# A change to a kernel

A Trainium2 kernel in Tile for eight cores. Each change is traced through the code before it is run; then its result is given, and at the end why.

## The inputs

From the reference program:

~~~python
kernel_name = 'mk_recurrent_d1_jaxref_r8_e7a584'
_drawn_inputs = setup_float32
def setup_float32(seed: int=0):
    np.random.seed(seed)
    _w = jnp.asarray
    def _L0_attn_setup():
        import jax, jax.numpy as jnp
        import numpy as np
        DIM = 512
        N_HEADS = 32
        HEAD_DIM = DIM // N_HEADS
        key = jax.random.key(0)
        k0, k1, k2, k3, k4 = jax.random.split(key, 5)
        B, T = (2, 256)
        x = jax.random.normal(k0, (B, T, DIM), dtype=jnp.float32)
        s = 1.0 / np.sqrt(DIM)
        wq = jax.random.normal(k1, (DIM, DIM), dtype=jnp.float32) * s
        wk = jax.random.normal(k2, (DIM, HEAD_DIM), dtype=jnp.float32) * s
        wv = jax.random.normal(k3, (DIM, HEAD_DIM), dtype=jnp.float32) * s
        wo = jax.random.normal(k4, (DIM, DIM), dtype=jnp.float32) * s
        return {'x': x, 'wq': wq, 'wk': wk, 'wv': wv, 'wo': wo}
    _L0_attn_in = _L0_attn_setup()
    def _L0_ffn_setup():
        import jax, jax.numpy as jnp
        import numpy as np
        THRESHOLD = 3.0
        def _ste_quant_rows(a):
            scale = jnp.max(jnp.abs(a), axis=-1, keepdims=True) / 127.0
            scale = jnp.maximum(scale, 1e-08)
            q = jnp.clip(jnp.round(a / scale), -127.0, 127.0) * scale
            return a + jax.lax.stop_gradient(q - a)
        def _linear8bit(x, W, b):
            col_max = jnp.max(jnp.abs(x), axis=tuple(range(x.ndim - 1)))
            outlier = col_max > THRESHOLD
            x_in = jnp.where(outlier, 0.0, x)
            x_out = jnp.where(outlier, x, 0.0)
            y = _ste_quant_rows(x_in) @ _ste_quant_rows(W).T
            y = y + x_out @ W.T + b
            return y
        key = jax.random.key(0)
        k1, k2, k3, k4, k5 = jax.random.split(key, 5)
        dim1, dim2 = (512, 2048)
        x = jax.random.normal(k1, (4, 256, dim1), dtype=jnp.float32)
        W1 = jax.random.normal(k2, (dim2, dim1), dtype=jnp.float32) * 0.02
        b1 = jax.random.normal(k3, (dim2,), dtype=jnp.float32) * 0.01
        W2 = jax.random.normal(k4, (dim1, dim2), dtype=jnp.float32) * 0.02
        b2 = jax.random.normal(k5, (dim1,), dtype=jnp.float32) * 0.01
        return {'x': x, 'W1': W1, 'b1': b1, 'W2': W2, 'b2': b2}
    _L0_ffn_in = _L0_ffn_setup()
    _d = {'L0_attn_x': _L0_attn_in['x'], 'L0_attn_wq': _L0_attn_in['wq'], 'L0_attn_wk': _L0_attn_in['wk'], 'L0_attn_wv': _L0_attn_in['wv'], 'L0_attn_wo': _L0_attn_in['wo'], 'L0_ffn_W1': _L0_ffn_in['W1'], 'L0_ffn_b1': _L0_ffn_in['b1'], 'L0_ffn_W2': _L0_ffn_in['W2'], 'L0_ffn_b2': _L0_ffn_in['b2']}
    _x0 = _d['L0_attn_x']
    _d['L0_attn_x'] = jax.random.normal(jax.random.fold_in(jax.random.key(0), 1), (4, 512, 512), dtype=_x0.dtype)
    del _x0
    return _d
def setup_float32(seed=0):
    import zlib
    import numpy as np
    out = dict(_drawn_inputs(seed))
    spreads = {}
    factors = {'L0_ffn_b1': 64.0, 'L0_ffn_b2': 62.185}
    for name, (base, spread) in spreads.items():
        noise = np.random.default_rng([zlib.crc32(name.encode()), seed]).standard_normal(out[name].shape)
        drawn = base * np.exp(spread * noise) if base else spread * noise
        out[name] = jnp.asarray(drawn.astype(out[name].dtype))
    for name, factor in factors.items():
        out[name] = (out[name] * factor).astype(out[name].dtype)
    return out
def setup_inputs():
    return {k: jnp.asarray(v).astype(jnp.bfloat16) for k, v in setup_float32(0).items()}
~~~

## The kernel

This version passes the check below. Parts that the changes do not touch are left out, as marked.

~~~python
from concourse import mybir
import concourse.bass as bass
from concourse.libnrt import ArmIdentity
from concourse.replica_groups import get_cc_xor_peer_info
ACT = mybir.ActivationFunctionType
OP = mybir.AluOpType
AX = mybir.AxisListType
BF = mybir.dt.bfloat16
F32 = mybir.dt.float32
I16 = mybir.dt.int16
MAGIC = 12582912.0
G8 = [list(range(8))]
# ... lines 13 to 21 left out
def kernel(tc, ins, outs):
# ... lines 23 to 32 left out
    out_d = outs[0][:, :, :]
    pid = nc.partition_id()
    par = pid % 2
    E = mybir.EngineType
    with (
# ... lines 38 to 40 left out
        tc.sbuf_pool(name="prob", bufs=8) as pp,
        tc.psum_pool(name="psS", bufs=2) as psS,
        tc.psum_pool(name="psO", bufs=1) as psO,
        tc.psum_pool(name="psM", bufs=2) as psM,
    ):
        xsrc = x_d.rearrange("o (h j s) c -> (o j) h s c", h=2, s=2)
        xt = wp.tile([128, 2, 2, 512], BF, name="xt")
        for h in range(2):
            nc.sync.dma_start(out=xt[:, h], in_=xsrc[:, h])
# ... lines 50 to 59 left out
        b1row = cp.tile([128, 2048], BF, name="b1row")
        wo = wp.tile([128, 4, 512], BF, name="wo")
        b2bc = cp.tile([128, 512], BF, name="b2bc")
        cm1 = wp.tile([128, 4], F32, name="cm1")
        cm1a = wp.tile([128, 8, 4], F32, name="cm1a")
        cm2 = wp.tile([128, 16], F32, name="cm2")
        cm2a = wp.tile([128, 8, 16], F32, name="cm2a")
        w1s = [wp.tile([128, 4, 128], BF, name=f"w1s{i}") for i in range(2)]
        w1a = [wp.tile([128, 8, 4, 128], BF, name=f"w1a{i}") for i in range(2)]
        w2s = wp.tile([128, 64, 16], BF, name="w2s")
        w2a = wp.tile([128, 8, 64, 16], BF, name="w2a")
        oa = [wp.tile([128, 8, 512], BF, name=f"oa{i}") for i in range(2)]
        shared = [cm1a[:], cm2a[:], w1a[0][:], w1a[1][:], w2a[:], oa[0][:], oa[1][:]]
# ... lines 73 to 75 left out
        ):
            def gather(i, dst, src, pat):
                inc = cc.remote_dma_broadcast_einops(dst, src, remote_sem=cc.sems[i], repeat=pat)
                cc.wait_inc(cc.sems[i], inc, acquire=[dst])
            eps = cp.tile([128, 1], F32, name="eps")
            nc.vector.memset(eps[:], 1e-5)
# ... lines 82 to 85 left out
            nc.vector.memset(b1row[:].bitcast(F32), 0.0)
            zz = cp.tile([128, 512], BF, name="zz")
            nc.gpsimd.memset(zz[:].bitcast(F32), 0.0)
            pwarm = psS.tile([128, 512], F32, name="pwarm", tag="s")
            def keep_warm(n):
                for _ in range(n):
                    nc.tensor.matmul(pwarm[:], lhsT=zz[:, 0:128], rhs=zz[:], start=True, stop=True)
            nc.sync.dma_start(out=b1row[0:1, :], in_=b1_d[None, :])
            nc.sync.dma_start(out=wo[:], in_=wo_d.rearrange("(t p) d -> p t d", p=128))
            nc.sync.dma_start(out=b2bc[:], in_=b2_d[None, :].to_broadcast([128, 512]))
            warm = cp.tile([128, 1], F32, name="warm")
            nc.scalar.activation(warm[:], eps[:], ACT.Sqrt)
# ... lines 98 to 103 left out
            vz = wp.tile([128, 4, 48], BF, name="vz")
            nc.vector.memset(vz[:], 0.0)
# ... lines 106 to 108 left out
            nc.vector.tensor_scalar(out=nidb[:], in0=idf[:], scalar1=-1.0, scalar2=None, op0=OP.mult)
# ... lines 110 to 115 left out
                                        base=par_v - 1, pattern=[[1, 64]], channel_multiplier=-1)
            mk = cp.tile([128, 64], BF, name="mk")
            onesb = cp.tile([128, 256], BF, name="onesb")
            nc.gpsimd.memset(onesb[:], 1.0)
            oz = cp.tile([128, 64], BF, name="oz")
            nc.gpsimd.memset(oz[:], 0.0)
            nc.gpsimd.memset(oz[:, 31:32], 1.0)
            oz0 = cp.tile([128, 32], BF, name="oz0")
            nc.gpsimd.memset(oz0[:], 1.0)
            nc.gpsimd.memset(oz0[:, 1:8], 0.0)
            wqp = wp.tile([128, 4, 8, 4, 32], BF, name="wqp")
            nc.gpsimd.memset(wqp[:].bitcast(F32), 0.0)
            sel = cp.tile([128, 4, 4, 2, 16], BF, name="sel")
            xn = wp.tile([128, 2, 2, 512], BF, name="xn")
            xT = wp.tile([128, 4, 4, 2, 64], BF, name="xT")
            def own(ct):
                return xT[:, ct, :, 0, :]
            tps = {}
            def tokens(s, h):
                return xt[:, h, bass.ds(par if s == 0 else 1 - par, 1), :].rearrange("p s c -> p (s c)")
            def stats(s, h, mv):
                st = wp.tile([128, 6], F32, name=f"st{s}{h}")
                nc.vector.bn_stats(out=st[:], in_=tokens(s, h))
                nc.vector.bn_aggr(out=mv, in_=st[:])
            def transposes(s, h):
                tp = psM.tile([128, 4, 128], BF, name="tp", tag="m")
                tps[s, h] = tp
                for ct in range(4):
                    nc.tensor.transpose(tp[:, ct], xn[:, s, h, ct * 128:(ct + 1) * 128], idb[:])
            def untranspose(s, h):
                nc.scalar.copy(xT[:, :, 2 * h:2 * h + 2, s, :], tps[s, h][:].rearrange("p c (b j) -> p c b j", b=2))
            def row_scale(mx, n, tag):
                sc = wp.tile([n, mx.shape[1]], F32, name=f"sc{tag}")
                iv = wp.tile([n, mx.shape[1]], F32, name=f"iv{tag}")
                nc.vector.tensor_scalar(out=sc[:], in0=mx, scalar1=1.0 / 127.0, scalar2=1e-8, op0=OP.mult, op1=OP.max)
                nc.vector.reciprocal(iv[:], sc[:])
                return sc, iv
            def quant(eng, dst, src, sc, iv, tag, width):
                y = wp.tile([128, width], F32, name=f"y{tag}", tag=f"y{width}")
                eng.tensor_scalar(out=y[:], in0=src, scalar1=iv, scalar2=MAGIC, op0=OP.mult, op1=OP.add)
                eng.tensor_scalar(out=dst, in0=y[:], scalar1=-MAGIC, scalar2=sc, op0=OP.add, op1=OP.mult)
            w1T = wp.tile([128, 2, 4, 128], BF, name="w1T")
            mxw1 = [wp.tile([128, 1], F32, name=f"mxw1{t}") for t in range(2)]
            mv0 = [wp.tile([128, 2], F32, name=f"mv0{h}") for h in range(2)]
            rs0 = [wp.tile([128, 1], F32, name=f"rs0{h}") for h in range(2)]
            q1 = wp.tile([128, 2, 512], BF, name="q1")
            yw1 = wp.tile([128, 2, 512], F32, name="yw1", tag="y4")
            kT = wp.tile([128, 4, 128], BF, name="kT")
            qT = wp.tile([128, 8, 256], BF, name="qT")
            def w1_max(t):
                nc.vector.tensor_reduce(out=mxw1[t][:], in_=w1[:, t], op=OP.max, axis=AX.X, apply_absolute_value=True)
            def normalise(h):
                nc.vector.reciprocal(rs0[h][:], rs0[h][:])
                nc.vector.tensor_scalar(out=xn[:, 0, h], in0=tokens(0, h), scalar1=mv0[h][:, 0:1], scalar2=rs0[h][:],
                                        op0=OP.subtract, op1=OP.mult)
            def w1_transposes(t):
                tp = psO.tile([128, 4, 128], BF, name="tpw", tag="od"[t])
                for ct in range(4):
                    nc.tensor.transpose(tp[:, ct], w1[:, t, ct * 128:(ct + 1) * 128], idb[:])
                return tp
            def w1_delta(t):
                pd = psO.tile([128, 4, 128], F32, name="pd", tag="od"[t])
                for ct in range(4):
                    c = slice(ct * 128, (ct + 1) * 128)
                    nc.tensor.matmul(pd[:, ct], lhsT=q1[:, t, c], rhs=idb[:], start=True, stop=False)
                    nc.tensor.matmul(pd[:, ct], lhsT=w1[:, t, c], rhs=nidb[:], start=False, stop=True)
                return pd
            def round1(eng, dst, src, iv):
                eng.tensor_scalar(out=dst, in0=src, scalar1=iv, scalar2=MAGIC, op0=OP.mult, op1=OP.add)
            def round2(eng, dst, src, sc):
                eng.tensor_scalar(out=dst, in0=src, scalar1=-MAGIC, scalar2=sc, op0=OP.add, op1=OP.mult)
            def q_weights(ct, e):
                src = wq[:, ct].rearrange("p (n e d) -> p n e d", e=2, d=16)[:, :, e]
                (nc.scalar.copy if e else nc.gpsimd.tensor_copy)(
                    wqp[:, ct, 4 * e:4 * e + 4, :, 0:16].rearrange("p g i d -> p (g i) d"), src)
            def q_group(g2, copy):
                pq = psM.tile([128, 2, 256], F32, name="pq", tag="m")
                for k in range(2):
                    for ct in range(4):
                        nc.tensor.matmul(pq[:, k], lhsT=wqp[:, ct, 4 * k + g2].rearrange("p i d -> p (i d)"),
# ... lines 196 to 225 stand in the diff
            for ct in range(4):
                q_weights(ct, 1)
            nc.scalar.copy(w1T[:, 1], tpw[1][:])
            pd1a = w1_delta(0)
            mv1 = wp.tile([128, 2, 2], F32, name="mv1")
            rs1 = wp.tile([128, 2], F32, name="rs1")
            nm1 = wp.tile([128, 2], F32, name="nm1")
            for h in range(2):
                stats(1, h, mv1[:, h])
            nc.vector.tensor_scalar(out=rs1[:], in0=mv1[:, :, 1], scalar1=1e-5, scalar2=None, op0=OP.add)
            nc.gpsimd.tensor_tensor(rs1[:], rs1[:], mhalf[:], op=OP.pow)
            q_group(0, nc.scalar.copy)
            def masks(cma, n, tag):
                cg = wp.tile([128, n], F32, name=f"cg{tag}")
                non = wp.tile([128, n], F32, name=f"non{tag}")
                keep = wp.tile([128, n], I16, name=f"keep{tag}")
                nc.vector.tensor_reduce(out=cg[:], in_=cma[:].rearrange("p r f -> p f r"), op=OP.max, axis=AX.X)
                nc.vector.tensor_scalar(out=non[:], in0=cg[:], scalar1=3.0, scalar2=None, op0=OP.is_le)
                nc.vector.tensor_scalar(out=keep[:], in0=cg[:], scalar1=3.0, scalar2=32767.0, op0=OP.is_le, op1=OP.mult)
                return cg, non, keep
            def tokens_max(m, tag):
                tp = psM.tile([128, 2, 128], BF, name="tp", tag="m")
                mx = wp.tile([128, 2], F32, name=f"mx{tag}")
                for t in range(2):
# ... lines 250 to 290 stand in the diff
                                 rhs=xT[:, ct].rearrange("p b s j -> p (b s j)"), start=ct == 0, stop=ct == 3)
            nc.scalar.copy(kT[:].rearrange("p b k -> p (b k)"), pk[:])
            pdx = [psS.tile([128, 2, 256], F32, name="pdx0", tag="s"), psM.tile([128, 2, 256], F32, name="pdx1", tag="m")]
            for h in range(2):
                for ct in range(4):
                    c = slice(ct * 128, (ct + 1) * 128)
# ... lines 297 to 303 stand in the diff
                nc.vector.scalar_tensor_tensor(out=xq[:, ct].rearrange("p (a b) -> p a b", a=4),
                                               in0=pdx[0][:, ct].rearrange("p (a b) -> p a b", a=4),
# ... lines 306 to 311 stand in the diff
            gather(2, w1a[1][:], w1s[1][:], "R p a b -> S p R a b")
            nc.vector.tensor_copy(mk[:], mk2[:, bass.ds(par, 1), :].rearrange("p s q -> p (s q)"))
            pv = psM.tile([128, 4, 16], F32, name="pv", tag="m")
            for kb in range(4):
# ... lines 316 to 330 stand in the diff
                                        apply_absolute_value=True)
            nc.gpsimd.memset(sel[:], 0.0)
            for G in range(4):
# ... lines 334 to 418 stand in the diff
                    next(steps, None)
            mxw2 = wp.tile([128, 1], F32, name="mxw2")
            q2 = wp.tile([128, 1024], BF, name="q2")
            w2T = wp.tile([128, 64, 16], BF, name="w2T")
            q2T = wp.tile([128, 64, 16], BF, name="q2T")
            mrow = wp.tile([1, 64], F32, name="mrow")
            mrow2 = wp.tile([1, 64, 2], F32, name="mrow2")
            w2x = {}
# ... lines 427 to 472 stand in the diff
            nc.vector.tensor_tensor(w2s[:], q2T[:], non2b[:].unsqueeze(1).to_broadcast([128, 64, 16]), op=OP.mult)
            nc.vector.tensor_tensor(w2s[:], w2s[:], w2T[:], op=OP.add)
            gather(4, w2a[:], w2s[:], "R p a b -> S p R a b")
            up2 = wp.tile([128, 16], F32, name="up2")
            nc.vector.tensor_scalar(out=up2[:], in0=non2[:], scalar1=1.0 - 2.0 ** 24, scalar2=2.0 ** 24, op0=OP.mult, op1=OP.add)
            hS = wp.tile([128, 16, 256], BF, name="hS")
            m2 = wp.tile([128, 16, 256], BF, name="m2", tag="m2")
            for i in range(16):
                if i % 2:
                    nc.scalar.mul(hS[:, i], hT[:, i], up2[:, i:i + 1])
                else:
                    nc.gpsimd.tensor_scalar(out=hS[:, i], in0=hT[:, i], scalar1=up2[:, i:i + 1], scalar2=0.0,
                                            op0=OP.mult, op1=OP.add)
                nc.vector.tensor_scalar(out=m2[:, i].bitcast(I16), in0=hT[:, i].bitcast(I16), scalar1=keep2[:, i:i + 1],
# ... lines 487 to 493 stand in the diff
            bc = psM.tile([128, 256], F32, name="bc", tag="m")
# ... lines 495 to 501 stand in the diff
            def h_scale(n):
                t, i = zs[n]
                zh[n] = ap.tile([128, 4, 128], F32, name="zh", tag="zh")
                c = slice(t * 128, (t + 1) * 128)
                nc.vector.tensor_tensor(zh[n][:], hS[:, i:i + 4, c], bc[:, c].unsqueeze(1).to_broadcast([128, 4, 128]), op=OP.mult)
            def h_round(n):
                t, i = zs[n]
                nc.vector.tensor_scalar(out=hq[:, t, i:i + 4], in0=zh[n][:], scalar1=MAGIC, scalar2=MAGIC,
                                        op0=OP.add, op1=OP.subtract)
            def ffn2(t, i):
                if i == 0:
                    py.append(psM.tile([128, 512], F32, name=f"py{t}", tag="m"))
                for k in range(i, i + 4):
                    nc.tensor.matmul(py[t][:], lhsT=hq[:, t, k], rhs=w2a[:, :, :, k], start=k == 0, stop=k == 15)
            zs = [(t, i) for t in range(2) for i in range(0, 16, 4)]
            h_scale(0)
            for n in range(8):
# ... lines 519 to 545 stand in the diff
                        to = get_cc_xor_peer_info(arm.logical, r, node_id_4=arm.node_id_4)
                        cc.remote_dma(oa[t][:, r], oa[t][:, 0], remote_sem=cc.sems[5 + t], pid=to.peer_pid,
                                      routing_id=to.peer_routing_id, dma_engine_mask=to.peer_dma_mask)
                    else:
                        cc.wait_inc(cc.sems[5 + t], arrivals(arm), acquire=[oa[t][:]])
# ... lines 551 to 553 stand in the diff
~~~

## The check

Each version is built for the chip and then run in the instruction-level simulator with its race detector on. The run must end, and the outputs must be finite and agree with the reference within bounds. A version can fail by a data race, a semaphore race, a deadlock, NaN or inf, wrong values, a read of memory that it has not written, or a refusal by the build. The simulator fills memory that was never written with NaN and refuses most reads of bytes that still belong to an earlier tile. Tile gives a tile its slot at its first write; tiles of one tag take their slots in the order in which the code first writes them, while other ready work may be reordered; a deadlock over slots is found when the kernel is built. The race detector takes semaphore waits and drains, with what follows from them, as order. Queue order serves between TensorE's matmuls and transposes, except in the row-tile case below; on another engine it does not order a compute instruction's write after an earlier compute instruction's read, whatever the distance. It also counts as data races, when nothing orders them, two engines on one PSUM bank and 32-partition quadrant, reads included; two matmuls from different row tiles of one tiling mode into one bank and quadrant; and two Pool instructions in which different Q7 cores both read or both write the same 16 partitions, the cores being counted from each operand's start partition. A wait on an engine's compute instruction covers its earlier compute instructions. Most reads of SBUF or PSUM bytes last written under another tensor's name are refused, padding included.

## Change 1, to the kernel above

~~~diff
--- before.py
+++ after.py
@@ -196,30 +196,29 @@
                                          rhs=own(ct), start=ct == 0, stop=ct == 3)
                 copy(qT[:, g2:g2 + 5:4], pq[:])
             keep_warm(6)
-            stats(0, 0, mv0[0][:])
-            nc.scalar.activation(rs0[0][:], mv0[0][:, 1:2], ACT.Sqrt, bias=eps[:])
-            normalise(0)
-            transposes(0, 0)
-            stats(0, 1, mv0[1][:])
-            nc.scalar.activation(rs0[1][:], mv0[1][:, 1:2], ACT.Sqrt, bias=eps[:])
-            nc.scalar.activation(warm[:], rs0[1][:], ACT.Exp, scale=0.0)
-            keep_warm(5)
+            for h in range(2):
+                stats(0, h, mv0[h][:])
+                nc.scalar.activation(rs0[h][:], mv0[h][:, 1:2], ACT.Sqrt, bias=eps[:])
+            nc.scalar.activation(warm[:], eps[:], ACT.Exp)
+            for h in range(2):
+                normalise(h)
+                transposes(0, h)
+                keep_warm(2)
             tpw = [w1_transposes(0)]
-            w1_max(0)
-            normalise(1)
-            transposes(0, 1)
             tpw.append(w1_transposes(1))
             cmh = wp.tile([128, 2, 4], F32, name="cmh")
             nc.vector.tensor_reduce(out=cmh[:, 0], in_=tps[0, 0][:], op=OP.max, axis=AX.X, apply_absolute_value=True)
             untranspose(0, 0)
-            scw10, ivw10 = row_scale(mxw1[0][:], 128, "w10")
             nc.vector.tensor_reduce(out=cmh[:, 1], in_=tps[0, 1][:], op=OP.max, axis=AX.X, apply_absolute_value=True)
             untranspose(0, 1)
             nc.vector.tensor_tensor(cm1[:], cmh[:, 0], cmh[:, 1], op=OP.max)
-            for ct in range(3):
-                q_weights(ct, 0)
+            q_weights(0, 0)
+            q_weights(1, 0)
+            gather(0, cm1a[:], cm1[:], "R p f -> S p R f")
+            w1_max(0)
+            scw10, ivw10 = row_scale(mxw1[0][:], 128, "w10")
+            q_weights(2, 0)
             round1(nc.gpsimd, yw1[:, 0], w1[:, 0], ivw10[:])
-            gather(0, cm1a[:], cm1[:], "R p f -> S p R f")
             round2(nc.gpsimd, q1[:, 0], yw1[:, 0], scw10[:])
             q_weights(3, 0)
             nc.scalar.copy(w1T[:, 0], tpw[0][:])
@@ -250,41 +249,41 @@
                     nc.tensor.transpose(tp[:, t], m[:, t * 128:(t + 1) * 128], idb[:])
                 return tp, mx
             _, non1, keep1 = masks(cm1a, 4, "1")
-            for ct in range(4):
-                nc.vector.scalar_tensor_tensor(out=w1s[0][:, ct], in0=pd1a[:, ct], scalar=non1[:, ct:ct + 1],
-                                               in1=w1T[:, 0, ct], op0=OP.mult, op1=OP.add)
-            gather(1, w1a[0][:], w1s[0][:], "R p a b -> S p R a b")
-            nc.vector.scalar_tensor_tensor(out=nm1[:], in0=mv1[:, :, 0], scalar=-1.0, in1=rs1[:], op0=OP.mult, op1=OP.mult)
             m1 = wp.tile([128, 4, 256], BF, name="m1")
             for ct in range(4):
                 nc.vector.tensor_scalar(out=m1[:, ct].rearrange("p (a b) -> p a b", a=4).bitcast(I16),
                                         in0=own(ct).bitcast(I16), scalar1=keep1[:, ct:ct + 1],
                                         scalar2=None, op0=OP.bitwise_and)
+            nc.vector.scalar_tensor_tensor(out=nm1[:], in0=mv1[:, :, 0], scalar=-1.0, in1=rs1[:], op0=OP.mult, op1=OP.mult)
+            for k in (2, 1):
+                nc.vector.tensor_tensor(m1[:, 0:k], m1[:, 0:k], m1[:, k:2 * k], op=OP.max)
+            tpx, mxx = tokens_max(m1[:, 0], "x")
+            for ct in range(4):
+                nc.vector.scalar_tensor_tensor(out=w1s[0][:, ct], in0=pd1a[:, ct], scalar=non1[:, ct:ct + 1],
+                                               in1=w1T[:, 0, ct], op0=OP.mult, op1=OP.add)
+            gather(1, w1a[0][:], w1s[0][:], "R p a b -> S p R a b")
             nc.scalar.activation(xn[:, 1, 0], tokens(1, 0), ACT.Identity, scale=rs1[:, 0:1], bias=nm1[:, 0:1])
             nc.gpsimd.tensor_scalar(out=xn[:, 1, 1], in0=tokens(1, 1), scalar1=rs1[:, 1:2], scalar2=nm1[:, 1:2],
                                     op0=OP.mult, op1=OP.add)
             for ct in range(4):
                 nc.gpsimd.tensor_copy(wkp[:, ct, :, 0:16], wk[:, ct].unsqueeze(1).to_broadcast([128, 4, 16]))
-            for k in (2, 1):
-                nc.vector.tensor_tensor(m1[:, 0:k], m1[:, 0:k], m1[:, k:2 * k], op=OP.max)
+            nc.vector.tensor_reduce(out=mxx[:], in_=tpx[:], op=OP.max, axis=AX.X)
             q_group(1, nc.scalar.copy)
             for h in range(2):
                 transposes(1, h)
                 untranspose(1, h)
-            tpx, mxx = tokens_max(m1[:, 0], "x")
+            sc1, iv1 = row_scale(mxx[:], 128, "x")
+            qx = wp.tile([128, 2, 512], BF, name="qx")
+            yx = [wp.tile([128, 512], F32, name=f"yx{h}") for h in range(2)]
+            xq = wp.tile([128, 4, 256], BF, name="xq")
+            for h in range(2):
+                round1(nc.vector, yx[h][:], xn[:, 0, h], iv1[:, h:h + 1])
+            for h in range(2):
+                round2(nc.vector, qx[:, h], yx[h][:], sc1[:, h:h + 1])
             w1_max(1)
-            nc.vector.tensor_reduce(out=mxx[:], in_=tpx[:], op=OP.max, axis=AX.X)
-            sc1, iv1 = row_scale(mxx[:], 128, "x")
             scw11, ivw11 = row_scale(mxw1[1][:], 128, "w11")
             round1(nc.gpsimd, yw1[:, 1], w1[:, 1], ivw11[:])
             round2(nc.gpsimd, q1[:, 1], yw1[:, 1], scw11[:])
-            qx = wp.tile([128, 2, 512], BF, name="qx")
-            yx = [wp.tile([128, 512], F32, name=f"yx{h}") for h in range(2)]
-            xq = wp.tile([128, 4, 256], BF, name="xq")
-            for h in range(2):
-                round1(nc.vector, yx[h][:], xn[:, 0, h], iv1[:, h:h + 1])
-            for h in range(2):
-                round2(nc.vector, qx[:, h], yx[h][:], sc1[:, h:h + 1])
             pk = psM.tile([128, 512], F32, name="pk", tag="m")
             for ct in range(4):
                 nc.tensor.matmul(pk[:], lhsT=wkp[:, ct].rearrange("p i d -> p (i d)"),
@@ -297,7 +296,6 @@
                     o = pdx[ct // 2][:, ct % 2, h * 128:(h + 1) * 128]
                     nc.tensor.matmul(o, lhsT=qx[:, h, c], rhs=idb[:], start=True, stop=False)
                     nc.tensor.matmul(o, lhsT=xn[:, 0, h, c], rhs=nidb[:], start=False, stop=True)
-            pd1b = w1_delta(1)
             dx = wp.tile([128, 2, 256], BF, name="dx")
             for ct in range(2):
                 nc.scalar.mul(dx[:, ct], pdx[1][:, ct], non1[:, 2 + ct:3 + ct])
@@ -306,6 +304,7 @@
                                                scalar=non1[:, ct:ct + 1], in1=own(ct), op0=OP.mult, op1=OP.add)
             nc.vector.tensor_tensor(xq[:, 2:4].rearrange("p c (a b) -> p c a b", a=4),
                                     dx[:].rearrange("p c (a b) -> p c a b", a=4), xT[:, 2:4, :, 0, :], op=OP.add)
+            pd1b = w1_delta(1)
             for ct in range(4):
                 nc.vector.scalar_tensor_tensor(out=w1s[1][:, ct], in0=pd1b[:, ct], scalar=non1[:, ct:ct + 1],
                                                in1=w1T[:, 1, ct], op0=OP.mult, op1=OP.add)
@@ -316,15 +315,25 @@
                 for ct in range(4):
                     nc.tensor.matmul(pv[:, kb], lhsT=xT[:, ct, kb].rearrange("p s j -> p (s j)"), rhs=wv[:, ct],
                                      start=ct == 0, stop=ct == 3)
+            nc.scalar.copy(vz[:, :, 16:32], pv[:])
+            q_group(2, nc.scalar.copy)
+            q_group(3, nc.scalar.copy)
             hT = wp.tile([128, 16, 256], BF, name="hT")
+            phs = {}
+            def ffn1_bias(t, rp):
+                n = t * 4 + rp
+                pool, tag = {2: (psO, "o"), 3: (psO, "d")}.get(n, (psM, "m"))
+                ph = phs[t, rp] = pool.tile([128, 2, 256], F32, name="ph", tag=tag)
+                for k in range(2):
+                    f0 = (rp * 2 + k) * 256 + t * 128
+                    nc.tensor.matmul(ph[:, k], lhsT=b1row[:, f0:f0 + 128], rhs=onesb[:], start=k == 0, stop=False,
+                                     skip_group_check=True)
             def ffn1(t, rp):
-                ph = psM.tile([128, 2, 256], F32, name="ph", tag="m")
+                ph = phs[t, rp]
                 for k in range(2):
-                    r = rp * 2 + k
-                    f0 = r * 256 + t * 128
-                    nc.tensor.matmul(ph[:, k], lhsT=b1row[:, f0:f0 + 128], rhs=onesb[:], start=True, stop=False)
                     for ct in range(4):
-                        nc.tensor.matmul(ph[:, k], lhsT=w1a[t][:, r, ct], rhs=xq[:, ct], start=False, stop=ct == 3)
+                        nc.tensor.matmul(ph[:, k], lhsT=w1a[t][:, rp * 2 + k, ct], rhs=xq[:, ct], start=False,
+                                         stop=k == 1 and ct == 3, skip_group_check=True)
                 i0 = rp * 4 + t
                 (nc.vector.tensor_copy if rp % 2 else nc.scalar.copy)(hT[:, i0:i0 + 3:2], ph[:])
                 nc.vector.tensor_reduce(out=cm2[:, i0:i0 + 3:2], in_=ph[:], op=OP.max, axis=AX.X,
@@ -334,85 +343,79 @@
                 nc.gpsimd.affine_select(out=sel[:, G], in_=sel[:, G], compare_op=OP.not_equal, fill=1.0, base=-G,
                                         pattern=[[-32, 4], [-4, 2], [0, 16]], channel_multiplier=1)
             aT = wp.tile([128, 4, 256], BF, name="aT")
-            offA = (0, 256)
-            offB = (0, 128)
+            first = ((0, 64), (0, 0, 0, 64))
+            start = ((0, 128), (0, 128, 256, 384))
+            nums, dens, probs = {}, {}, {}
+            def score(half, G, e, u, kT, qT):
+                es = (0, 1) if half == 0 else (e,)
+                w = 192 if half == 0 else 448
+                s_ = psS.tile([128, 2, 512], F32, name="s", tag="s")
+                p = probs[half, G, e, u] = pp.tile([128, 2, len(es), w], BF, name="p", tag=f"p{half}")
+                for n, e_ in enumerate(es):
+                    for kb in range(len(first[half])):
+                        f, c = first[half][kb], n * w + start[half][kb]
+                        for v in range(2):
+                            r0 = 32 * (2 * u + v)
+                            nc.tensor.matmul(s_[:, v, c:c + 128 - f], lhsT=kT[r0:r0 + 17, kb],
+                                             rhs=qT[r0:r0 + 17, e_ * 4 + G, 128 * half + f:128 * half + 128],
+                                             start=True, stop=True, tile_position=(r0, 0))
+                nc.scalar.activation(p[:].rearrange("p v e n -> p v (e n)"), s_[:, :, 0:len(es) * w], ACT.Exp, scale=0.25)
+                for n in range(len(es)):
+                    d = p[:, :, n].rearrange("p v (x q) -> p v x q", q=64)
+                    d = d[:, :, 0:3:2, :] if half == 0 else d[:, :, 4:7:2, :]
+                    nc.gpsimd.tensor_tensor(d, d, mk[:].unsqueeze(1).unsqueeze(1).to_broadcast([128, 2, 2, 64]), op=OP.mult)
+            def values(half, G, es):
+                if G == 0 and 0 in es:
+                    nums[half] = psO.tile([128, 4, 128], F32, name="num", tag="o")
+                    dens[half] = psO.tile([128, 128], F32, name="den", tag="d")
+                num, den, nkb = nums[half], dens[half], len(first[half])
+                for nd in range(2):
+                    for e in es:
+                        g = e * 4 + G
+                        for kb in range(nkb):
+                            f, c = first[half][kb], start[half][kb]
+                            for i in range(4):
+                                u, v = divmod(i, 2)
+                                if half == 0:
+                                    rhs = probs[0, G, 0, u][:, v, e, c:c + 128 - f]
+                                else:
+                                    rhs = probs[1, G, e, u][:, v, 0, c:c + 128 - f]
+                                beg, end = G == 0 and e == 0 and kb == 0, G == 3 and e == 1 and kb == nkb - 1
+                                if nd == 0:
+                                    o, lhs = num[32 * i:32 * i + 32, G, f:128], vz[:, kb, 16 - 16 * e:48 - 16 * e]
+                                else:
+                                    o, lhs = den[32 * i:32 * i + 32, f:128], oz[:, 31 - g:63 - g] if g else oz0[:]
+                                nc.tensor.matmul(o, lhsT=lhs, rhs=rhs, start=beg, stop=end, skip_group_check=True,
+                                                 tile_position=(0, 32 * i))
+            def heads(half):
+                rd = ap.tile([128, 128], BF, name="rd", tag="rd")
+                ns = ap.tile([128, 4, 128], F32, name="ns", tag="ns")
+                nc.scalar.copy(ns[:], nums[half][:])
+                with nc.allow_low_precision("softmax weights are bf16"):
+                    nc.vector.reciprocal(rd[:], dens[half][:])
+                pb = psS.tile([128, 4, 128], F32, name="pb", tag="s")
+                for G in range(4):
+                    nc.tensor.matmul(pb[:, G], lhsT=sel[:, G].rearrange("p i e d -> p (i e d)"), rhs=rd[:],
+                                     start=True, stop=True)
+                nc.vector.tensor_tensor(aT[:, :, 128 * half:128 * half + 128], ns[:], pb[:], op=OP.mult)
             def attention(kT, qT):
-                ns = wp.tile([128, 4, 256], F32, name="ns", tag="ns")
-                den = psO.tile([128, 256], F32, name="den", tag="d")
-                pA, pB = {}, {}
-                def score(G, j):
-                    if j < 4:
-                        e, u = divmod(j, 2)
-                        sA = psS.tile([128, 2, 512], F32, name="sA", tag="s")
-                        p = pA[G, e, u] = pp.tile([128, 2, 448], BF, name="pA", tag="pA")
-                        for kb in range(2):
-                            n = 256 - 64 * kb
-                            for v in range(2):
-                                r0 = 32 * (2 * u + v)
-                                nc.tensor.matmul(sA[:, v, offA[kb]:offA[kb] + n], lhsT=kT[r0:r0 + 17, kb],
-                                                 rhs=qT[r0:r0 + 17, e * 4 + G, 64 * kb:256], start=True, stop=True,
-                                                 tile_position=(r0, 0))
-                        nc.scalar.activation(p[:], sA[:, :, 0:448], ACT.Exp, scale=0.25)
-                        d = p[:].rearrange("p h (x q) -> p h x q", q=64)[:, :, 0:5:4, :]
-                        nc.gpsimd.tensor_tensor(d, d, mk[:].unsqueeze(1).unsqueeze(1).to_broadcast([128, 2, 2, 64]), op=OP.mult)
-                    else:
-                        u = j - 4
-                        sB = psS.tile([128, 2, 512], F32, name="sB", tag="s")
-                        p = pB[G, u] = pp.tile([128, 4, 192], BF, name="pB", tag="pB")
-                        for e in range(2):
-                            for kb in range(2):
-                                n = 128 - 64 * kb
-                                for v in range(2):
-                                    r0 = 32 * (2 * u + v)
-                                    c0 = e * 192 + offB[kb]
-                                    nc.tensor.matmul(sB[:, v, c0:c0 + n], lhsT=kT[r0:r0 + 17, 2 + kb],
-                                                     rhs=qT[r0:r0 + 17, e * 4 + G, 128 + 64 * kb:256], start=True, stop=True,
-                                                     tile_position=(r0, 0))
-                        nc.scalar.activation(p[:].rearrange("p (v e) n -> p v (e n)", v=2), sB[:, :, 0:384], ACT.Exp, scale=0.25)
-                        d = p[:].rearrange("p h (x q) -> p h x q", q=64)[:, :, 0:3:2, :]
-                        nc.gpsimd.tensor_tensor(d, d, mk[:].unsqueeze(1).unsqueeze(1).to_broadcast([128, 4, 2, 64]), op=OP.mult)
-                po = {}
-                def values(G):
-                    if G % 2 == 0:
-                        po[0] = psO.tile([128, 2, 256], F32, name="po", tag="o")
-                    for nd in range(2):
-                        for e in range(2):
-                            for kb in range(4):
-                                for i in range(4):
-                                    u, v = i // 2, i % 2
-                                    if kb < 2:
-                                        rhs = pA[G, e, u][:, v, offA[kb]:offA[kb] + 256 - 64 * kb]
-                                    else:
-                                        rhs = pB[G, u][:, 2 * v + e, offB[kb - 2]:offB[kb - 2] + 256 - 64 * kb]
-                                    g = e * 4 + G
-                                    if nd == 0:
-                                        o, lhs = po[0][32 * i:32 * i + 32, G % 2, 64 * kb:256], vz[:, kb, 16 - 16 * e:48 - 16 * e]
-                                        first = G % 2 == 0 and e == 0 and kb == 0
-                                        last = G % 2 == 1 and e == 1 and kb == 3
-                                    else:
-                                        o, lhs = den[32 * i:32 * i + 32, 64 * kb:256], oz[:, 31 - g:63 - g] if g else oz0[:]
-                                        first = G == 0 and e == 0 and kb == 0
-                                        last = G == 3 and e == 1 and kb == 3
-                                    nc.tensor.matmul(o, lhsT=lhs, rhs=rhs, start=first, stop=last,
-                                                     skip_group_check=True, tile_position=(0, 32 * i))
-                    nc.scalar.copy(ns[:, G], po[0][:, G % 2])
                 for G in range(4):
-                    for j in range(6):
-                        score(G, j)
+                    for u in range(2):
+                        score(0, G, 0, u, kT, qT)
+                    yield
+                    if G:
+                        values(0, G - 1, (0, 1))
+                values(0, 3, (0, 1))
+                heads(0)
+                for G in range(4):
+                    for e in range(2):
+                        for u in range(2):
+                            score(1, G, e, u, kT, qT)
                         yield
-                        if j == 2 and G:
-                            values(G - 1)
-                            yield
-                values(3)
-                rd = wp.tile([128, 256], BF, name="rd", tag="rd")
-                with nc.allow_low_precision("softmax weights are bf16"):
-                    nc.vector.reciprocal(rd[:], den[:])
-                for k in range(2):
-                    pb = psS.tile([128, 2, 256], F32, name="pb", tag="s")
-                    for G in range(2):
-                        nc.tensor.matmul(pb[:, G], lhsT=sel[:, 2 * k + G].rearrange("p i e d -> p (i e d)"), rhs=rd[:],
-                                         start=True, stop=True)
-                    nc.vector.tensor_tensor(aT[:, 2 * k:2 * k + 2], ns[:, 2 * k:2 * k + 2], pb[:], op=OP.mult)
+                        if e and G:
+                            values(1, G - 1, (0, 1))
+                values(1, 3, (0, 1))
+                heads(1)
             steps = attention(kT, qT)
             def attend(n):
                 for _ in range(n):
@@ -427,46 +430,46 @@
             def w2_max():
                 nc.vector.tensor_reduce(out=mxw2[:], in_=w2[:], op=OP.max, axis=AX.X, apply_absolute_value=True)
             def w2_row():
-                pr = psM.tile([1, 128], F32, name="pr", tag="m")
+                pr = psS.tile([1, 128], F32, name="pr", tag="s")
                 nc.tensor.transpose(pr[:], mxw2[:], idf[:])
                 nc.vector.tensor_reduce(out=mrow[:], in_=pr[:].rearrange("p (o h) -> p o h", h=2), op=OP.max, axis=AX.X)
                 nc.vector.tensor_copy(mrow2[:], mrow[:].unsqueeze(2).to_broadcast([1, 64, 2]))
             def w2_quant():
-                pc = psM.tile([128, 1], F32, name="pc", tag="m")
+                pc = psS.tile([128, 1], F32, name="pc", tag="s")
                 nc.tensor.matmul(pc[:], lhsT=mrow2[:].rearrange("p o h -> p (o h)"), rhs=one1[:], start=True, stop=True)
                 sc, iv = row_scale(pc[:], 128, "w2")
                 yw2 = wp.tile([128, 1024], F32, name="yw2", tag="y4")
                 round1(nc.gpsimd, yw2[:], w2[:], iv[:])
                 round2(nc.gpsimd, q2[:], yw2[:], sc[:])
             def w2_transposes(src, dst, f):
-                tp = psM.tile([128, 8, 128], BF, name="tp", tag="m")
+                tp = psS.tile([128, 8, 128], BF, name="tp", tag="s")
                 for i in range(8):
                     nc.tensor.transpose(tp[:, i], src[:, i * 128:(i + 1) * 128], idb[:])
                 nc.scalar.mul(dst[:].rearrange("p o (h i) -> p h i o", h=2), tp[:].rearrange("p i (o h) -> p h i o", h=2), f)
+            for rp in range(4):
+                ffn1_bias(0, rp)
+            ffn1(0, 0)
+            w2_max()
+            ffn1(0, 1)
             attend(1)
-            nc.scalar.copy(vz[:, :, 16:32], pv[:])
-            w2_max()
-            ffn1(0, 0)
+            ffn1(0, 2)
+            ffn1(0, 3)
+            for rp in range(2):
+                ffn1_bias(1, rp)
             w2_row()
             attend(1)
-            ffn1(0, 1)
+            ffn1(1, 0)
             w2_quant()
-            ffn1(0, 2)
-            attend(1)
-            ffn1(0, 3)
+            ffn1(1, 1)
+            for rp in range(2, 4):
+                ffn1_bias(1, rp)
             w2_transposes(w2, w2T, 2.0 ** -24)
             attend(1)
-            ffn1(1, 0)
-            ffn1(1, 1)
-            attend(1)
-            w2_transposes(q2, q2T, 1.0)
             ffn1(1, 2)
             ffn1(1, 3)
             gather(3, cm2a[:], cm2[:], "R p f -> S p R f")
+            w2_transposes(q2, q2T, 1.0)
             attend(1)
-            q_group(2, nc.scalar.copy)
-            attend(1)
-            q_group(3, nc.scalar.copy)
             cg2, non2, keep2 = masks(cm2a, 16, "2")
             non2b = wp.tile([128, 16], BF, name="non2b")
             nc.vector.tensor_copy(non2b[:], non2[:])
@@ -487,7 +490,7 @@
                                         scalar2=None, op0=OP.bitwise_and)
             for k in (8, 4, 2, 1):
                 nc.vector.tensor_tensor(m2[:, 0:k], m2[:, 0:k], m2[:, k:2 * k], op=OP.max)
-            attend(5)
+            attend(2)
             tph, mxh = tokens_max(m2[:, 0], "h")
             nc.vector.tensor_reduce(out=mxh[:], in_=tph[:], op=OP.max, axis=AX.X)
             sc2, iv2 = row_scale(mxh[:], 128, "h")
@@ -495,7 +498,6 @@
             for t in range(2):
                 nc.tensor.matmul(bc[:, t * 128:(t + 1) * 128], lhsT=iv2[:, t:t + 1].to_broadcast([128, 128]),
                                  rhs=idf[:], start=True, stop=True)
-            attend(1)
             hq = wp.tile([128, 2, 16, 128], BF, name="hq", tag="m2")
             py = []
             zh = {}
@@ -519,27 +521,22 @@
                 if n < 7:
                     h_scale(n + 1)
                 h_round(n)
-            for n in range(8):
-                attend(1)
-                ffn2(*zs[n])
-            attend(99)
-            sO = wp.tile([128, 2, 512], BF, name="sO")
-            for t in range(2):
+            od = out_d.rearrange("b (h j s) c -> j h b s c", h=2, s=2)
+            rank = nc.sync.partition_id()
+            us = {}
+            def gate(t):
+                y = ap.tile([128, 512], F32, name="y", tag="y")
+                th = ap.tile([128, 512], F32, name="th", tag="th")
+                us[t] = ap.tile([128, 512], BF, name="u", tag="u")
+                nc.vector.scalar_tensor_tensor(out=y[:], in0=py[t][:], scalar=sc2[:, t:t + 1], in1=b2bc[:], op0=OP.mult, op1=OP.add)
+                nc.scalar.activation(th[:], y[:], ACT.Tanh, scale=0.5)
+                nc.vector.scalar_tensor_tensor(out=us[t][:], in0=th[:], scalar=1.0, in1=y[:], op0=OP.add, op1=OP.mult)
+            def output(t):
                 pw = psS.tile([128, 512], F32, name="pw", tag="s")
                 for G in range(4):
                     nc.tensor.matmul(pw[:], lhsT=aT[:, G, t * 128:(t + 1) * 128], rhs=wo[:, G], start=G == 0, stop=G == 3)
-                nc.scalar.mul(sO[:, t], pw[:], 0.5)
-            od = out_d.rearrange("b (h j s) c -> j h b s c", h=2, s=2)
-            rank = nc.sync.partition_id()
-            for t in range(2):
-                y = ap.tile([128, 512], F32, name="y", tag="y")
-                th = ap.tile([128, 512], F32, name="th", tag="th")
-                u = ap.tile([128, 512], BF, name="u", tag="u")
-                nc.vector.scalar_tensor_tensor(out=y[:], in0=py[t][:], scalar=sc2[:, t:t + 1], in1=b2bc[:], op0=OP.mult, op1=OP.add)
-                nc.scalar.activation(th[:], y[:], ACT.Tanh, scale=0.5)
-                nc.vector.scalar_tensor_tensor(out=u[:], in0=th[:], scalar=1.0, in1=y[:], op0=OP.add, op1=OP.mult)
-                nc.vector.tensor_tensor(u[:], u[:], sO[:, t], op=OP.mult)
-                nc.vector.tensor_tensor(oa[t][:, 0], u[:], xt[:, t, bass.ds(par, 1), :].rearrange("p s c -> p (s c)"), op=OP.add)
+                nc.vector.scalar_tensor_tensor(out=us[t][:], in0=pw[:], scalar=0.5, in1=us[t][:], op0=OP.mult, op1=OP.mult)
+                nc.vector.tensor_tensor(oa[t][:, 0], us[t][:], xt[:, t, bass.ds(par, 1), :].rearrange("p s c -> p (s c)"), op=OP.add)
                 for arm in tc.SwitchCoreId([E.Pool], n=128):
                     r = arm.logical % 8
                     if r:
@@ -551,3 +548,15 @@
                 with tc.If(rank == 0):
                     nc.sync.dma_start(out=od[:, t].rearrange("j b s c -> j b (s c)"),
                                       in_=oa[t][:].rearrange("j (b s) c -> j b (s c)", s=2))
+            for n in range(4):
+                ffn2(*zs[n])
+                if n % 2:
+                    attend(1)
+            gate(0)
+            output(0)
+            for n in range(4, 8):
+                ffn2(*zs[n])
+                attend(1)
+            gate(1)
+            attend(99)
+            output(1)
~~~

### Trace

1. Hunks in order.
 - Prologue: both `stats`/`Sqrt` come first, then `normalise`/`transposes`/`keep_warm(2)`. `gather(0)` moves before `w1_max(0)` and its quantisation. Touches psM "m", psO "o"/"d", psS "s" (`pwarm`, through `keep_warm`), sem 0.
 - Middle: `m1`, its max tree and `tokens_max` move before `w1s[0]` and `gather(1)`; `w1_max(1)` moves after `qx`.
 - `pd1b` moves after the `xq` add (psO "d").
 - `vz` copy and `q_group(2)`, `q_group(3)` move up. `ffn1` is split into `ffn1_bias` plus accumulation, with two `ph` tiles in psO "o"/"d".
 - Attention is rewritten by query half: `p0`, `p1`, `num`, `den`, `rd`, `ns`, `pb`.
 - w2 scratch tiles move from psM to psS; the `attend` calls are redistributed.
 - Tail: `gate(t)`/`output(t)`. Output 0, with its Pool switch and sync `If`, now stands before ffn2 of t=1.

2. Prologue. `activation(warm[:], eps[:], ACT.Exp)` reads `eps`, which the memset wrote. `normalise(h)` inverts `rs0[h]` after its Sqrt. psM holds `tps[0,0]` and `tps[0,1]` in its two slots; `pq` of `q_group(0)` needs the first, freed by `cmh[:, 0]` and `untranspose(0, 0)`, both earlier in the code. `cm1` is written from both `cmh` halves before `gather(0)`. `ivw10` is made before `round1` reads it.

3. Does the early `gather(0)` put Pool in a cycle? Its send needs `cm1`, from DVE, PE and earlier work; nothing there waits for `q1`, the Pool work now behind it. Every core sends before it waits. Closed.

4. Middle. `masks(cm1a…)` gives `keep1` before `m1`. The tree runs k=2 (0:2 with 2:4), then k=1 (0 with 1). psM first writes then run: tpx, pq1, tps[1,0], tps[1,1], pk, pdx1, pv, pq2, pq3. tpx is read by the `mxx` reduce before `q_group(1)`, pq1 by a scalar copy, tps[1,h] by `untranspose(1, h)`, pk by `kT`. pdx1 is read by `nc.scalar.mul(dx…)` and pv by the moved `vz` copy, ahead of pq2. Each third tile waits only on a reader that stands earlier. `nm1` is written before the Identity activation and the Pool `xn[:, 1, 1]`.

5. `pd1b`: tag "d" held `tpw[1]`, freed by `nc.scalar.copy(w1T[:, 1], tpw[1][:])`. `q1[:, 1]` is rounded before it. Closed.

6. FFN1 accumulation. `start=k==0` on the bias: `ph` is [128,2,256] F32 = 2048 bytes, one bank. For k=0 the start clears the bank's bits and columns 0–255 are written. For k=1 there is no start; are stale bits possible in columns 256–511? The Trainium skill's PSUM page says a first matmul clears the bits of the whole 2 KiB bank over the written quadrants, here all four, so k=1 overwrites. The eight later matmuls have `start=False` and add. No other start enters that tile's bank while it lives. K=128 with `b1row` zero below row 0, so the bias counts once.

7. FFN1 slots. t=0: rp 0,1 in psM, rp 2 (n=2) in "o", rp 3 (n=3) in "d". "o" had `pd1a`, read by `w1s[0]`; "d" had `pd1b`, read by `w1s[1]`; both reads come earlier. t=1: n=4..7, all psM. Biases (1,0),(1,1) come after `ffn1(0,0)` and `ffn1(0,1)` are consumed; biases (1,2),(1,3) come after `ffn1(1,0)` and `ffn1(1,1)`. Two psM tiles are live at most, and the w2 tiles now sit in psS. No cycle.

8. Score geometry, half 0: w=192. kb 0 covers queries 0–127 at columns 0–127; kb 1 has f=64, queries 64–127 at 128–191. With two e the columns run 0–383, and exp reads `0:384`: all written. The diagonal blocks are x=0 and x=2, `0:3:2`. Half 1: w=448, kb 0,1,2 at 0,128,256 and kb 3 with f=64 at 384–447; the diagonals are x=4 and x=6, `4:7:2`. Keys 2 and 3 do not reach queries 0–127, so leaving them out of half 0 is the causal pattern.

9. Row tiles. `r0 = 32 * (2 * u + v)` and `s_[:, v, …]` with 512 F32 per v: v=0 is one bank, v=1 the next. Within one tile each bank sees one row tile. u=1 uses another tile, and slot reuse waits for the exp. No row-tile bank conflict. PSUM: psS 2×2 banks, "o" 1, "d" 1, psM 2, eight in all.

10. Generator steps. Half 0 yields after scores G=0,1,2,3 (yields 1–4), with values(0,0) in call 3, values(0,1) in call 4. Call 5 runs values(0,2), values(0,3), `heads(0)`, then half 1 G=0 e=0. Calls 6, 7, 8 score (0,1), (1,0), (1,1). Call 9 does values(1,0) and scores (2,0); call 11 does values(1,1). A later call does values(1,2), values(1,3) and `heads(1)`. Attend calls: four in the FFN1 section, `attend(2)` gives 5 and 6, n=1 and n=3 give 7 and 8, n=4..7 give 9–12, and `attend(99)` finishes.

11. Is `aT[:, G, 0:128]` written before `output(0)`? Call 5 contains `heads(0)`, before ffn2. `output(1)` follows `attend(99)`. Queries index h*128+j (xT blocks 2h, 2h+1), so half t matches token tile t. Closed.

12. Tile p1 slots, `bufs=8`: four per G. When G=1 is scored eight are live; call 9 issues values(1,0) before the scores of G=2. Exactly eight suffice. p0 needs at most four. "o": num 0 is first written in call 3, after `ffn1(0,2)` is read; num 1 in call 9, after `heads(0)` copies num 0. "d" goes likewise with `ffn1(0,3)` and `rd`.

13. Values. `beg` at G=0, e=0, kb=0 for each i clears quadrant i of the bank; later G columns find clear bits and overwrite, kb 1 and e=1 add. The four column tiles share row tile 0. For den, `oz0` fills row 0 and rows 8–31, so no reciprocal of zero arises there; rows 1–7 are filled by g=1..7. In `heads`, `sel[:, G]` picks rd row 32i+4e+G for output row 32i+16e+d, matching num. The four `pb` starts clear bits only; each region is one complete matmul. ScalarE reads num and VectorE den in different banks.

14. Operand legality. The mask multiplies are Pool on SBUF, [128,2,2,64]. `scalar_tensor_tensor(in0=pw, scalar=0.5, in1=us[t])` has one PSUM input. `pb` with SBUF `ns` likewise. The Pool operands of the mask multiplies start at partition 0, so cores meet their own partitions. SBUF: wp loses ns 4096, rd 512 and sO 2048 bytes; ap gains 2304 per buffer. `ap`'s bufs are left out; with two the sum falls.

15. Tail. psM: tph, bc, py0, py1. py0 takes tph's slot after `mxh`; py1 takes bc's after the last `h_scale`, issued before all ffn2. `gate(0)` reads py0 after n=3, where k reached 15. Does rank 0's Pool wait inside `output(0)` close a cycle, with mask multiplies now behind it? Peers only send there, and their sends need gathers 0–4, whose rank-0 sends precede this wait. sems[5] and sems[6] stay separate, and `oa[0]` is not rewritten. The `SwitchCoreId` and `If` bodies are as before; only later work crosses them, under Tile's tracking.

16. w2 scratch in psS: pr, pc and tp are each read right after being written, by DVE or ACT, with no dependence on later score tiles. `one1` and the context lines are left out, but unchanged.

17. Weighing. No fault was followed to a failure. The riskiest new access is the no-start k=1 bias write, closed by `start=k==0` clearing the whole bank. Next is `output(0)` amid attention, closed by `heads(0)` in call 5, and the eight p1 slots, which fit exactly. The remaining doubt is control flow in mid-pipeline and the unseen pool sizes. The forecast is a pass.

Verdict before the run: it passes the check (chance of passing: 84 in 100).

### Result

The version passed the check.

## Why change 1 passed

A near version deadlocked:

~~~text
concourse.bass_interp.DeadlockException: Deadlock detected!
Tile num_649 (needed by I-651, InstMatmult from kernel.py::388) is waiting for a slot of tag 'o' of pool 'psO' (bufs=1); all of that tag's slots are held by ph_604.
If the tiles on a line above must be live at the same time, raise bufs= for their tag or give some of them another tag.
Core 0, ins I-652, InstMatmult from kernel.py::388 deadlocked waiting for instruction I-651, InstMatmult from kernel.py::388 to start in instruction I-652
Core 0, ins I-653, InstMatmult from kernel.py::388 deadlocked waiting for instruction I-652, InstMatmult from kernel.py::388 to start in instruction I-653
[cut]
~~~

From that version to this one:

~~~diff
--- before.py
+++ after.py
@@ -323,5 +323,5 @@
             def ffn1_bias(t, rp):
                 n = t * 4 + rp
-                pool, tag = ((psM, "m"), (psM, "m"), (psO, "o"), (psO, "d"))[n % 4]
+                pool, tag = {2: (psO, "o"), 3: (psO, "d")}.get(n, (psM, "m"))
                 ph = phs[t, rp] = pool.tile([128, 2, 256], F32, name="ph", tag=tag)
                 for k in range(2):
@@ -459,9 +459,9 @@
             w2_row()
             attend(1)
-            for rp in range(2, 4):
-                ffn1_bias(1, rp)
             ffn1(1, 0)
             w2_quant()
             ffn1(1, 1)
+            for rp in range(2, 4):
+                ffn1_bias(1, rp)
             w2_transposes(w2, w2T, 2.0 ** -24)
             attend(1)
~~~

The deciding place is PSUM tag "o" (`bufs=1`), shared by FFN1's `ph` tiles and attention's `num`. The third attend call runs `values(0, 0)`, which first writes `num`; it stands before `ffn1(1, 2)`. A `phs[1, 2]` in "o" would then be biased but not yet accumulated or read.

The near version did that. `[n % 4]` sent n=6 to "o", and `ffn1_bias(1, 2)` was written before that attend call. The message says `num_649` waits for "o", held by `ph_604`; the message does not name the iteration, but of the two `ph` tiles that this version puts in "o" only `phs[1, 2]` has its reads written after the `num` matmuls, so it is that one. That tile is freed only by the reads in `ffn1(1, 2)`, which are written after the `num` matmuls, and the message shows matmuls queued behind I-651.

In the passing version `.get(n, (psM, "m"))` keeps n=4..7 in "m", so "o" is last held by `phs[0, 2]`, read in `ffn1(0, 2)` before the third call. "m" has two slots, so the second edit is likely needed too: biases (1,2) and (1,3) now follow `ffn1(1, 0)` and `ffn1(1, 1)`, which free those slots. Left ahead of `ffn1(1, 0)`, they would likely deadlock on "m" (not run).

The message gives the tag, its single slot and the holder; that a slot is held until the tile's last access is Tile's rule, and the order comes from the code.

On a chip. No chip run of this version is shown, and a pass in the simulator leaves that open.

The trace in hindsight. Steps 7 and 12 decided it: n=4..7 stay in psM with two tiles live at most, and `num` comes "after `ffn1(0,2)` is read". Step 10's call count recounts correctly.

Step 15 is false in "rank 0's Pool wait": the printed `cc.wait_inc` has no `block_collective=True`, so it executes nothing and holds no engine; later accesses to `oa[t]` wait, here the sync DMA. Its conclusion of no cycle stands.

Step 14's space sum is conditional on the left-out `ap` bufs; step 16 rests on the left-out `one1`. The result settles both doubts, and that of the mid-pipeline switch, for the checker only.

To carry over. When accumulation tiles are opened early in a PSUM tag shared with another phase, follow each slot in code order and check that its last reader stands before the next tile's first write, including writes hidden in generator calls.
